# A change to a kernel

A Trainium2 kernel in Tile for eight cores. Each change is traced through the code before it is run; then its result is given, and at the end why.

## The inputs

From the reference program:

~~~python
kernel_name = 'mk_xattn_ffn_d1_seqx_r4_ccf8cf'
~~~

The reference program's inputs, by name, type and shape, before any split over the cores:

~~~text
x: bfloat16 [4, 512, 512]
ctx_1024: bfloat16 [4, 512, 256]
L0_xattn_in_proj_w: bfloat16 [512, 256]
L0_xattn_conv_w: bfloat16 [512, 4]
L0_xattn_conv_b: bfloat16 [512]
L0_xattn_x_proj_w: bfloat16 [48, 512]
L0_xattn_dt_proj_w: bfloat16 [512, 16]
L0_xattn_dt_proj_b: bfloat16 [512]
L0_xattn_A_log: bfloat16 [512, 16]
L0_xattn_D: bfloat16 [512]
L0_ffn_w_gate: bfloat16 [2048, 512]
L0_ffn_w_up: bfloat16 [2048, 512]
L0_ffn_w_down: bfloat16 [512, 2048]
~~~

## The kernel

This version passes the check below.

~~~python
import concourse.bass as bass
from concourse import mybir
F32 = mybir.dt.float32
BF = mybir.dt.bfloat16
AF = mybir.ActivationFunctionType
ALU = mybir.AluOpType
PSUM = bass.MemoryType.PSUM
P = 128
L = 512
NS = 16
CH = 128
NCH = L // CH
SEG = CH + 2
HN = 8
TOK = 64
EPS = 1e-5
GROUPS = [list(range(8))]
def input_shard_spec():
    bat = ("core_a", "core_b")
    all8 = ("core_a", "core_b", "hbm")
    return {
        "x": (bat, None, None),
        "ctx_1024": (bat, None, None),
        "L0_xattn_dt_proj_w": ("hbm", None),
        "L0_xattn_dt_proj_b": ("hbm",),
        "L0_xattn_A_log": ("hbm", None),
        "L0_xattn_D": ("hbm",),
        "L0_ffn_w_gate": (all8, None),
        "L0_ffn_w_up": (all8, None),
        "L0_ffn_w_down": (None, all8),
    }
def kernel(tc, ins, outs):
    nc = tc.nc
    V, S, G, T, SP = nc.vector, nc.scalar, nc.gpsimd, nc.tensor, nc.sync
    out = outs[0]
    from contextlib import ExitStack
    with ExitStack() as es:
        sb = es.enter_context(tc.tile_pool(name="sb", bufs=1))
        w1 = es.enter_context(tc.tile_pool(name="w1", bufs=2))
        pp = es.enter_context(tc.tile_pool(name="pp", bufs=3, space=PSUM))
        py = es.enter_context(tc.tile_pool(name="py", bufs=2, space=PSUM))
        pf = es.enter_context(tc.tile_pool(name="pf", bufs=1, space=PSUM))
        es.enter_context(tc.manual_schedule())
        pr_es = ExitStack()
        pr = pr_es.enter_context(tc.tile_pool(name="pr", bufs=1))
        def t(shape, dt, name):
            return sb.tile(shape, dt, name=name)
        def tp(shape, dt, name):
            return pr.tile(shape, dt, name=name)
        def flat(x):
            return x[:].rearrange("p a b -> p (a b)")
        wgT = t([P, 8, 4 * 256], BF, "wgT")
        wuT = t([P, 8, 4 * 256], BF, "wuT")
        wdT = t([P, 8, 2 * 512], BF, "wdT")
        wgs = t([P, 4, 256], BF, "wgs")
        wus = t([P, 4, 256], BF, "wus")
        wds = t([P, 2, 512], BF, "wds")
        xsend = [t([P, 8, 32], BF, f"xsend{c}") for c in range(NCH)]
        xrecv = [t([P, 8, 32], BF, f"xrecv{c}") for c in range(NCH)]
        osend = [t([P, 256], BF, f"osend{c}") for c in range(NCH)]
        orecv = [t([P, 8, 256], BF, f"orecv{c}") for c in range(NCH)]
        shared = [wgT[:], wuT[:], wdT[:]] + [a[:] for a in xrecv] + [a[:] for a in orecv]
        ctx_sb = tp([P, 4, 256], BF, "ctx_sb")
        W_sb = tp([P, 4, 256], BF, "W_sb")
        cw_sb = tp([P, 4, 4], BF, "cw_sb")
        cb_sb = tp([P, 4], BF, "cb_sb")
        xp_sb = tp([P, 512], BF, "xp_sb")
        dtw_sb = tp([P, 2, P], BF, "dtw_sb")
        al_sb = tp([P, 2, NS], BF, "al_sb")
        dtb_sb = tp([P, 2], BF, "dtb_sb")
        D_sb = tp([P, 2], BF, "D_sb")
        xz = tp([P, 2, L], BF, "xz")
        xc = t([P, 4, 256], BF, "xc")
        wg_sb = tp([P, 2, 512], BF, "wg_sb")
        wu_sb = tp([P, 2, 512], BF, "wu_sb")
        wd_sb = t([P, 4, 256], BF, "wd_sb")
        ctx_src = ins["ctx_1024"][0].rearrange("(lb p) d -> p lb d", p=P)
        ones = t([P, P], BF, "ones")
        onesd = t([P, P], BF, "onesd")
        ident = t([P, P], BF, "ident")
        V.memset(ones[:], 1.0)
        G.affine_select(
            out=ident[:], in_=ones[:], compare_op=ALU.is_equal, fill=0.0, base=0,
            pattern=[[-1, P]], channel_multiplier=1,
        )
        G.memset(xp_sb[:], 0.0)
        G.memset(dtw_sb[:], 0.0)
        S.preload_act_table_set("exp_and_others")
        SP.dma_start(out=W_sb[:], in_=ins["L0_xattn_in_proj_w"][:, :].rearrange("(et p) d -> p et d", p=P))
        SP.dma_start(out=cw_sb[:], in_=ins["L0_xattn_conv_w"][:, :].rearrange("(et p) k -> p et k", p=P))
        SP.dma_start(out=ctx_sb[:], in_=ctx_src)
        SP.dma_start(out=al_sb[:], in_=ins["L0_xattn_A_log"][:, :].rearrange("(et p) n -> p et n", p=P))
        SP.dma_start(out=wg_sb[:], in_=ins["L0_ffn_w_gate"][:, :].rearrange("(hb p) d -> p hb d", p=P))
        SP.dma_start(out=xp_sb[0:48, :], in_=ins["L0_xattn_x_proj_w"][:, :])
        SP.dma_start(out=cb_sb[:], in_=ins["L0_xattn_conv_b"][:].rearrange("(et p) -> p et", p=P))
        SP.dma_start(out=dtw_sb[:, :, 0:16], in_=ins["L0_xattn_dt_proj_w"][:, :].rearrange("(et p) r -> p et r", p=P))
        SP.dma_start(out=dtb_sb[:], in_=ins["L0_xattn_dt_proj_b"][:].rearrange("(et p) -> p et", p=P))
        hs = SP.snap(SP.partition_id() % 2)
        SP.dma_start(
            out=xz[:], in_=ins["x"][0][bass.ds(hs * 256, 256), :].rearrange("(et p) l -> p et l", p=P)
        )
        hv = V.snap(V.partition_id() % 2)
        SP.dma_start(out=wu_sb[:], in_=ins["L0_ffn_w_up"][:, :].rearrange("(hb p) d -> p hb d", p=P))
        SP.dma_start(out=wd_sb[:], in_=ins["L0_ffn_w_down"][:, :].rearrange("(db p) h -> p db h", p=P))
        SP.dma_start(out=D_sb[:], in_=ins["L0_xattn_D"][:].rearrange("(et p) -> p et", p=P))
        SP.dma_start(
            out=xc[:], in_=ins["x"][0][:, bass.ds(hs * 256, 256)].rearrange("(lb p) e -> p lb e", p=P)
        )
        nsem = 3 + 2 * NCH
        cc = es.enter_context(tc.collective(replica_groups=GROUPS, shared_outs=shared, sems=nsem))
        sems = list(cc.sems)
        def bcast(dst, src, sem, **kw):
            inc = cc.remote_dma_broadcast_einops(dst, src, remote_sem=sem, **kw)
            cc.wait_inc(sem, inc, acquire=[dst])
        V.memset(onesd[:], 1.0 / 512.0)
        nonesd = t([P, P], BF, "nonesd")
        V.memset(nonesd[:], -1.0 / 512.0)
        xin = tp([P, 4, 3 + L], BF, "xin")
        V.memset(xin[:, :, 0:3], 0.0)
        sel = tp([P, NS, P], BF, "sel")
        V.tensor_copy(sel[:], ident[:, 16:32].unsqueeze(2).to_broadcast([P, NS, P]))
        NAB = 4
        abuf = [t([P, HN, SEG], F32, f"abuf{i}") for i in range(NAB)]
        bbuf = [t([P, HN, SEG], BF, f"bbuf{i}") for i in range(NAB)]
        for i in range(NAB):
            G.memset(abuf[i][:, :, 0:2], 0.0)
            G.memset(bbuf[i][:, :, 0:2], 0.0)
        mhalf = t([P, 2], F32, "mhalf")
        G.memset(mhalf[:], -0.5)
        nb = [0]
        slots = [(pp, "pro"), (pp, "pro"), (pp, "pro"), (py, "y"), (py, "y"), (pf, "g"), (pf, "u"), (pf, "o")]
        def bank(shape, dt):
            pool, tag = slots[nb[0] % 8]
            nb[0] += 1
            return pool.tile(shape, dt, name="bk_" + tag, tag=tag)
        def transposes(blocks, ncols=1024):
            ps = bank([P, ncols], BF)
            for i, blk in enumerate(blocks):
                T.transpose(ps[:, i * P:(i + 1) * P], blk, ident[:])
            return ps
        ctxT = tp([P, 2, L], BF, "ctxT")
        WT = tp([P, 2, 512], BF, "WT")
        diagw = tp([P, 4, 4, P], BF, "diagw")
        xpT = tp([P, 4, P], BF, "xpT")
        dtT = tp([P, 256], BF, "dtT")
        u = t([P, 4, L], BF, "u")
        xdbl = t([P, L], BF, "xdbl")
        delta = t([P, 2, L], F32, "delta")
        du = t([P, 2, L], BF, "du")
        uown = t([P, 2, L], BF, "uown")
        Bbc = t([P, NCH, NS, CH], BF, "Bbc")
        Cbc = t([P, NCH, NS, CH], BF, "Cbc")
        bc_dram = nc.dram_tensor("bc_dram", [NCH, 32, CH], BF)
        HL = 256
        wps = bank([P, P], F32)
        for i in range(24):
            T.matmul(wps[:], ones[:], ones[:], start=True, stop=True)
        for e2 in range(2):
            ps = transposes([W_sb[:, et, db * P:(db + 1) * P] for db in range(2) for et in (2 * e2, 2 * e2 + 1)], 512)
            dst, src = WT[:, :, e2 * 256:e2 * 256 + 256], ps[:].rearrange("p (a b) -> p a b", a=2)
            if e2 == 0:
                S.copy(dst, src)
            else:
                V.tensor_copy(dst, src)
        for k in range(4):
            for et in range(2):
                V.tensor_scalar(diagw[:, et, k, :], ident[:], cw_sb[:, et, k:k + 1], None, ALU.mult)
            for et in range(2, 4):
                G.tensor_scalar(diagw[:, et, k, :], ident[:], cw_sb[:, et, k:k + 1], None, ALU.mult)
        for lh in range(2):
            ps = transposes([ctx_sb[:, lb, db * P:(db + 1) * P] for db in range(2) for lb in range(2 * lh, 2 * lh + 2)], 512)
            dst, src = ctxT[:, :, lh * 256:lh * 256 + 256], ps[:].rearrange("p (a b) -> p a b", a=2)
            if lh == 1:
                S.copy(dst, src)
            else:
                V.tensor_copy(dst, src)
        aexp = t([P, 2, NS], F32, "aexp")
        Aneg = t([P, 2, NS], F32, "Aneg")
        S.activation(aexp[:], al_sb[:], AF.Exp)
        G.tensor_scalar(Aneg[:], aexp[:], -1.0, None, ALU.mult)
        def inproj(l0):
            for e2 in range(2):
                ps = bank([P, 2, HL], F32)
                for e in range(2):
                    et = 2 * e2 + e
                    for db in range(2):
                        T.matmul(ps[:, e, :], WT[:, db, et * P:(et + 1) * P], ctxT[:, db, l0:l0 + HL], start=db == 0, stop=db == 1)
                dst = xin[:, 2 * e2:2 * e2 + 2, 3 + l0:3 + l0 + HL]
                if e2 == 1:
                    S.copy(dst, ps[:])
                else:
                    V.tensor_copy(dst, ps[:])
        cb_f = t([P, 4], F32, "cb_f")
        def conv(l0, e2):
            ps = bank([P, 2, HL], F32)
            for e in range(2):
                et = 2 * e2 + e
                for k in range(4):
                    T.matmul(ps[:, e, :], diagw[:, et, k, :], xin[:, et, l0 + k:l0 + k + HL], start=k == 0, stop=k == 3)
            for e in range(2):
                et = 2 * e2 + e
                S.activation(u[:, et, l0:l0 + HL], ps[:, e, :], AF.Silu, bias=cb_f[:, et:et + 1])
        inproj(0)
        S.preload_act_table_set("silu_and_others")
        V.tensor_copy(cb_f[:], cb_sb[:])
        ps = transposes([wg_sb[:, hb, db * P:(db + 1) * P] for db in range(4) for hb in range(2)])
        V.tensor_copy(flat(wgs), ps[:])
        bcast(wgT[:], flat(wgs), sems[0], repeat="R p f -> S p R f")
        inproj(256)
        ps = transposes([xp_sb[:, et * P:(et + 1) * P] for et in range(4)], 512)
        V.tensor_copy(flat(xpT), ps[:])
        ps = transposes([dtw_sb[:, et, :] for et in range(2)], 256)
        V.tensor_copy(dtT[:], ps[:])
        st = t([P, 2, 6], F32, "st")
        mv = t([P, 2, 2], F32, "mv")
        for et in range(2):
            V.bn_stats(st[:, et, :], xz[:, et, :])
        for et in range(2):
            V.bn_aggr(mv[:, et, :], st[:, et, :])
        ve = t([P, 2], F32, "ve")
        rstd = t([P, 2], F32, "rstd")
        V.tensor_scalar(ve[:], mv[:, :, 1], EPS, None, ALU.add)
        G.tensor_tensor(rstd[:], ve[:], mhalf[:, 0:2], ALU.pow)
        zt = tp([P, 2, L], BF, "zt")
        sz = t([P, 2, L], BF, "sz")
        dtb_f = t([P, 2], F32, "dtb_f")
        V.tensor_copy(dtb_f[:], dtb_sb[:])
        conv(0, 0)
        conv(0, 1)
        conv(256, 0)
        def xproj(l0):
            ps = bank([P, HL], F32)
            for et in range(4):
                T.matmul(ps[:], xpT[:, et, :], u[:, et, l0:l0 + HL], start=et == 0, stop=et == 3)
            V.tensor_copy(xdbl[:, l0:l0 + HL], ps[:])
        def bounce(src, c0):
            SP.dma_start(
                out=bc_dram[c0:c0 + 2, :, :].rearrange("c n l -> n c l"), in_=src.rearrange("n (c l) -> n c l", c=2),
            )
        def dtproj(l0):
            ps = bank([P, 2, HL], F32)
            for et in range(2):
                T.matmul(ps[:, et, :], dtT[:, et * P:(et + 1) * P], xdbl[:, l0:l0 + HL], start=True, stop=True)
            return ps
        def softplus(ps, l0):
            for et in range(2):
                S.activation(delta[:, et, l0:l0 + HL], ps[:, et, :], AF.Softplus, bias=dtb_f[:, et:et + 1])
        def own(l0):
            V.tensor_copy(uown[:, :, l0:l0 + HL], u[:, bass.ds(hv * 2, 2), l0:l0 + HL])
        def mkdu(l0):
            V.tensor_tensor(du[:, :, l0:l0 + HL], delta[:, :, l0:l0 + HL], uown[:, :, l0:l0 + HL], ALU.mult)
        def load_bc(c, which):
            if which == 0:
                SP.dma_start(out=Bbc[:, c, :, :], in_=bc_dram[c, 0:16, :].partition_broadcast(P))
            else:
                SP.dma_start(out=Cbc[:, c, :, :], in_=bc_dram[c, 16:32, :].partition_broadcast(P))
        xproj(0)
        bounce(xdbl[16:48, 0:256], 0)
        load_bc(0, 1)
        load_bc(1, 0)
        load_bc(1, 1)
        conv(256, 1)
        for et in range(2):
            V.tensor_scalar(zt[:, et, :], xz[:, et, :], mv[:, et, 0:1], rstd[:, et:et + 1], ALU.subtract, ALU.mult)
        S.activation(flat(sz), flat(zt), AF.Silu)
        S.preload_act_table_set("softplus")
        pe0 = dtproj(0)
        xproj(256)
        pe1 = dtproj(256)
        softplus(pe0, 0)
        softplus(pe1, 256)
        S.preload_act_table_set("exp_and_others")
        Bp = []
        for q in range(4):
            ps = bank([P, 4, CH], F32)
            for i in range(4):
                T.matmul(ps[:, i, :], sel[:, q * 4 + i, :], xdbl[:, 0:CH], start=True, stop=True)
            Bp.append(ps)
        own(0)
        own(256)
        ps = transposes([wu_sb[:, hb, db * P:(db + 1) * P] for db in range(4) for hb in range(2)])
        V.tensor_copy(flat(wus), ps[:])
        ps = transposes([wd_sb[:, db, hb * P:(hb + 1) * P] for hb in range(2) for db in range(4)])
        V.tensor_copy(flat(wds), ps[:])
        bcast(wuT[:], flat(wus), sems[1], repeat="R p f -> S p R f")
        bcast(wdT[:], flat(wds), sems[2], repeat="R p f -> S p R f")
        mkdu(0)
        diagD = t([P, 2, P], BF, "diagD")
        def exps(g):
            c, et, hf = g // 4, (g % 4) // 2, g % 2
            a = abuf[g % NAB]
            for n in range(HN):
                S.activation(
                    a[:, n, 2:], delta[:, et, c * CH:(c + 1) * CH], AF.Exp, scale=Aneg[:, et, hf * HN + n:hf * HN + n + 1]
                )
        def bmul(g):
            c, et, hf = g // 4, (g % 4) // 2, g % 2
            b = bbuf[g % NAB]
            dus = du[:, et, c * CH:(c + 1) * CH]
            if c == 0:
                for q in range(2):
                    V.tensor_tensor(
                        b[:, q * 4:q * 4 + 4, 2:], dus.unsqueeze(1).to_broadcast([P, 4, CH]), Bp[hf * 2 + q][:], ALU.mult,
                    )
            else:
                V.tensor_tensor(
                    b[:, :, 2:], dus.unsqueeze(1).to_broadcast([P, HN, CH]), Bbc[:, c, hf * HN:(hf + 1) * HN, :], ALU.mult,
                )
        exps(0)
        bmul(0)
        xT = t([P, 2, L], BF, "xT")
        ps = transposes([xc[:, lb, et * P:(et + 1) * P] for et in range(2) for lb in range(4)])
        V.tensor_copy(flat(xT), ps[:])
        for et in range(2):
            V.tensor_scalar(diagD[:, et, :], ident[:], D_sb[:, et:et + 1], None, ALU.mult)
        bmul(1)
        xd2 = t([P, HL], BF, "xd2")
        wgv = wgT[:].rearrange("p r (d h) -> p r d h", d=4)
        wuv = wuT[:].rearrange("p r (d h) -> p r d h", d=4)
        wdv = wdT[:].rearrange("p r (h d) -> p r h d", h=2)
        def rest():
            mkdu(256)
            G.tensor_copy(xd2[:], xdbl[:, 256:512])
            bounce(xd2[16:48, :], 2)
            for c in (2, 3):
                load_bc(c, 0)
                load_bc(c, 1)
            yield
        pr_es.close()
        wk = es.enter_context(tc.tile_pool(name="wk", bufs=2, reuse_waits="tile"))
        def ffn(c):
            last = c == NCH - 1
            r = xrecv[c]
            rv = r[:].rearrange("p (b h) (e t) -> p b h e t", h=2, e=2)
            def rt(i):
                return rv[:, :, i // 2, i % 2, :]
            yield
            xcp = pp.tile([P, 4, TOK], F32, name="xcp", tag="pro")
            for i in range(4):
                T.matmul(xcp[:, i, :], ident[:], rt(i), start=True, stop=False)
                for j in range(4):
                    T.matmul(xcp[:, i, :], nonesd[:], rt(j), start=False, stop=j == 3)
            yield
            sq = wk.tile([P, 4, TOK], BF, name="sq", tag="sq")
            S.activation(flat(sq), flat(xcp), AF.Square)
            xcn = wk.tile([P, 4, TOK], BF, name="xcn", tag="xcn")
            S.copy(flat(xcn), flat(xcp))
            var = pp.tile([P, TOK], F32, name="var", tag="pro")
            for i in range(4):
                T.matmul(var[0:TOK, 0:1], sq[:, i, :], onesd[:, 0:1], start=i == 0, stop=i == 3)
            yield
            vee = wk.tile([TOK, 1], F32, name="vee", tag="vee")
            V.tensor_scalar(vee[:], var[0:TOK, 0:1], EPS, None, ALU.add)
            rs = wk.tile([TOK, 1], F32, name="rs", tag="rs")
            G.tensor_tensor(rs[:], vee[:], mhalf[0:TOK, 0:1], ALU.pow)
            dg = wk.tile([TOK, TOK], BF, name="dg", tag="dg")
            G.tensor_scalar(dg[:], ident[0:TOK, 0:TOK], rs[:, 0:1], None, ALU.mult)
            rb = pp.tile([P, TOK], F32, name="rb", tag="pro")
            if not last:
                yield
            T.matmul(rb[:], ones[0:TOK, :], dg[:], start=True, stop=True)
            yield
            xn = wk.tile([P, 4, TOK], BF, name="xn", tag="xn")
            V.tensor_tensor(xn[:], xcn[:], rb[:].unsqueeze(1).to_broadcast([P, 4, TOK]), ALU.mult)
            gts = []
            def gate_up(q):
                g = pf.tile([P, 8, TOK], F32, name="g", tag="g")
                up = pf.tile([P, 8, TOK], F32, name="up", tag="u")
                for ps, wv in ((g, wgv), (up, wuv)):
                    for hb in range(8):
                        H = q * 8 + hb
                        for d in range(4):
                            T.matmul(ps[:, hb, :], wv[:, H // 2, d, (H % 2) * P:(H % 2 + 1) * P], xn[:, d, :], start=d == 0, stop=d == 3)
                return g, up
            def act(g, up):
                gt = wk.tile([P, 8 * TOK], BF, name="gated", tag="gated")
                gts.append(gt)
                if last:
                    sg = wk.tile([P, 8 * TOK], BF, name="sg", tag="sg")
                    S.activation(sg[:], flat(g), AF.Silu)
                    return sg, up, gt
                th = wk.tile([P, 8 * TOK], BF, name="fth", tag="fth")
                uc = wk.tile([P, 8 * TOK], BF, name="uc", tag="uc")
                S.activation(th[:], flat(g), AF.Tanh, scale=0.5)
                S.activation(uc[:], flat(up), AF.Copy, scale=0.5)
                return th, g, uc, gt
            def gated(ts):
                if last:
                    sg, up, gt = ts
                    V.tensor_tensor(gt[:], sg[:], flat(up), ALU.mult)
                    return
                th, g, uc, gt = ts
                sg = wk.tile([P, 8 * TOK], BF, name="sg", tag="sg")
                V.scalar_tensor_tensor(sg[:], th[:], 1.0, flat(g), ALU.add, ALU.mult)
                G.tensor_tensor(gt[:], sg[:], uc[:], ALU.mult)
            p0 = gate_up(0)
            if not last:
                yield
            t0 = act(*p0)
            if not last:
                yield
            gated(t0)
            p1 = gate_up(1)
            if not last:
                yield
            t1 = act(*p1)
            if not last:
                yield
            gated(t1)
            yield
            o = pf.tile([P, 4, TOK], F32, name="o", tag="o")
            for d in range(4):
                T.matmul(o[:, d, :], ident[:], rt(d), start=True, stop=False)
                for H in range(16):
                    T.matmul(o[:, d, :], wdv[:, H // 2, H % 2, d * P:(d + 1) * P], gts[H // 8][:, (H % 8) * TOK:(H % 8 + 1) * TOK], start=False, stop=H == 15)
            if not last:
                yield
            x3 = wk.tile([P, 4, TOK], BF, name="x3", tag="x3")
            S.copy(x3[:].rearrange("p (e h) k -> p h e k", h=2), o[:].rearrange("p (h e) k -> p h e k", h=2))
            tr = pp.tile([P, 256], BF, name="tr", tag="pro")
            for q in range(2):
                T.transpose(tr[:, q * P:(q + 1) * P], x3[:, 2 * q:2 * q + 2, :].rearrange("p a b -> p (a b)"), ident[:])
            if not last:
                yield
            S.copy(osend[c][:], tr[:])
            bcast(orecv[c][:], osend[c][:], sems[3 + NCH + c], repeat="R p f -> S p R f")
            for k in range(2):
                for b in range(4):
                    eng = S if last and b % 2 else SP
                    eng.dma_start(
                        out=out[b, c * CH:(c + 1) * CH, :].rearrange("(R t) (k d) -> t R k d", t=16, k=2)[:, :, k, :],
                        in_=orecv[c][k * 64 + b * 16:k * 64 + b * 16 + 16, :, :],
                    )
            yield
        NB = NCH * 4
        live = [rest()]
        def step():
            for gen in list(live):
                if next(gen, "end") == "end":
                    live.remove(gen)
        hcs = {}
        ys = {}
        def scan(g):
            c, et, hf = g // 4, (g % 4) // 2, g % 2
            a, b = abuf[g % NAB], bbuf[g % NAB]
            h = wk.tile([P, HN, SEG], BF, name="h", tag="h", bufs=4)
            V.tensor_tensor_scan(
                h[:].rearrange("p n s -> p (n s)"), a[:].rearrange("p n s -> p (n s)"),
                b[:].rearrange("p n s -> p (n s)"), 0.0, ALU.mult, ALU.add,
            )
            hc = wk.tile([P, HN, CH], BF, name="hc", tag="hc", bufs=3)
            eng = V if g == NB - 1 else G
            eng.tensor_tensor(hc[:], h[:, :, 2:], Cbc[:, c, hf * HN:(hf + 1) * HN, :], ALU.mult)
            hcs[g] = hc
            if c < NCH - 1:
                G.tensor_copy(b[:, :, 1], h[:, :, SEG - 1])
        def accum(g):
            c, et, hf = g // 4, (g % 4) // 2, g % 2
            l0, l1 = c * CH, (c + 1) * CH
            if hf == 0:
                ys[g // 2] = py.tile([P, CH], F32, name="y", tag="y")
            y = ys[g // 2]
            if hf == 0:
                T.matmul(y[:], diagD[:, et, :], uown[:, et, l0:l1], start=True, stop=False)
            hc = hcs.pop(g)
            for n in range(HN):
                T.matmul(y[:], ident[:], hc[:, n, :], start=False, stop=(hf == 1 and n == HN - 1))
            if hf == 1:
                gt = wk.tile([P, CH], BF, name="gt", tag="gt")
                V.tensor_tensor(gt[:], y[:], sz[:, et, l0:l1], ALU.mult)
                V.tensor_tensor(
                    xsend[c][:].rearrange("p s (e t) -> p s e t", e=2)[:, :, et, :],
                    gt[:].rearrange("p (s t) -> p s t", s=8),
                    xT[:, et, l0:l1].rearrange("p (s t) -> p s t", s=8), ALU.add,
                )
                if et == 1:
                    bcast(xrecv[c][:], xsend[c][:], sems[3 + c], rearrange="R p S f -> S p R f")
                    live.append(ffn(c))
        exps(1)
        for g in range(NB + 1):
            if g + 2 < NB:
                exps(g + 2)
            if g < NB:
                scan(g)
            if g >= 1:
                accum(g - 1)
            if g + 2 < NB:
                bmul(g + 2)
            step()
            if g >= NB - 4:
                step()
        S.preload_act_table_set("silu_and_others")
        while live:
            step()
~~~

## The check

Each version is built for the chip and then run in the instruction-level simulator with its race detector on. The run must end, and the outputs must be finite and agree with the reference within bounds. A version can fail by a data race, a semaphore race, a deadlock, NaN or inf, wrong values, a read of memory that it has not written, or a refusal by the build. The simulator fills memory that was never written with NaN and refuses most reads of bytes that still belong to an earlier tile. Tile gives a tile its slot at its first write; tiles of one tag take their slots in the order in which the code first writes them, while other ready work may be reordered; a deadlock over slots is found when the kernel is built. The race detector takes semaphore waits and drains, with what follows from them, as order. Queue order serves between TensorE's matmuls and transposes, except in the row-tile case below; on another engine it does not order a compute instruction's write after an earlier compute instruction's read, whatever the distance. It also counts as data races, when nothing orders them, two engines on one PSUM bank and 32-partition quadrant, reads included; two matmuls from different row tiles of one tiling mode into one bank and quadrant; and two Pool instructions in which different Q7 cores both read or both write the same 16 partitions, the cores being counted from each operand's start partition. A wait on an engine's compute instruction covers its earlier compute instructions. Most reads of SBUF or PSUM bytes last written under another tensor's name are refused, padding included.

## Change 1, to the kernel above

~~~diff
--- before.py
+++ after.py
@@ -57,8 +57,8 @@
         wds = t([P, 2, 512], BF, "wds")
         xsend = [t([P, 8, 32], BF, f"xsend{c}") for c in range(NCH)]
         xrecv = [t([P, 8, 32], BF, f"xrecv{c}") for c in range(NCH)]
-        osend = [t([P, 256], BF, f"osend{c}") for c in range(NCH)]
-        orecv = [t([P, 8, 256], BF, f"orecv{c}") for c in range(NCH)]
+        osend = [t([P, 256], BF, f"osend{c}") for c in range(NCH - 1)] + [t([TOK, 512], BF, "osend_l")]
+        orecv = [t([P, 8, 256], BF, f"orecv{c}") for c in range(NCH - 1)] + [t([TOK, 8, 512], BF, "orecv_l")]
         shared = [wgT[:], wuT[:], wdT[:]] + [a[:] for a in xrecv] + [a[:] for a in orecv]
         ctx_sb = tp([P, 4, 256], BF, "ctx_sb")
         W_sb = tp([P, 4, 256], BF, "W_sb")
@@ -113,12 +113,12 @@
             inc = cc.remote_dma_broadcast_einops(dst, src, remote_sem=sem, **kw)
             cc.wait_inc(sem, inc, acquire=[dst])
         V.memset(onesd[:], 1.0 / 512.0)
+        epst = t([P, 1], F32, "epst")
+        V.memset(epst[:], EPS)
         nonesd = t([P, P], BF, "nonesd")
         V.memset(nonesd[:], -1.0 / 512.0)
         xin = tp([P, 4, 3 + L], BF, "xin")
         V.memset(xin[:, :, 0:3], 0.0)
-        sel = tp([P, NS, P], BF, "sel")
-        V.tensor_copy(sel[:], ident[:, 16:32].unsqueeze(2).to_broadcast([P, NS, P]))
         NAB = 4
         abuf = [t([P, HN, SEG], F32, f"abuf{i}") for i in range(NAB)]
         bbuf = [t([P, HN, SEG], BF, f"bbuf{i}") for i in range(NAB)]
@@ -153,7 +153,7 @@
         bc_dram = nc.dram_tensor("bc_dram", [NCH, 32, CH], BF)
         HL = 256
         wps = bank([P, P], F32)
-        for i in range(24):
+        for i in range(26):
             T.matmul(wps[:], ones[:], ones[:], start=True, stop=True)
         for e2 in range(2):
             ps = transposes([W_sb[:, et, db * P:(db + 1) * P] for db in range(2) for et in (2 * e2, 2 * e2 + 1)], 512)
@@ -162,11 +162,6 @@
                 S.copy(dst, src)
             else:
                 V.tensor_copy(dst, src)
-        for k in range(4):
-            for et in range(2):
-                V.tensor_scalar(diagw[:, et, k, :], ident[:], cw_sb[:, et, k:k + 1], None, ALU.mult)
-            for et in range(2, 4):
-                G.tensor_scalar(diagw[:, et, k, :], ident[:], cw_sb[:, et, k:k + 1], None, ALU.mult)
         for lh in range(2):
             ps = transposes([ctx_sb[:, lb, db * P:(db + 1) * P] for db in range(2) for lb in range(2 * lh, 2 * lh + 2)], 512)
             dst, src = ctxT[:, :, lh * 256:lh * 256 + 256], ps[:].rearrange("p (a b) -> p a b", a=2)
@@ -174,6 +169,12 @@
                 S.copy(dst, src)
             else:
                 V.tensor_copy(dst, src)
+        def taps(eng, et):
+            for k in range(4):
+                eng.tensor_scalar(diagw[:, et, k, :], ident[:], cw_sb[:, et, k:k + 1], None, ALU.mult)
+        taps(V, 0)
+        taps(V, 1)
+        taps(G, 3)
         aexp = t([P, 2, NS], F32, "aexp")
         Aneg = t([P, 2, NS], F32, "Aneg")
         S.activation(aexp[:], al_sb[:], AF.Exp)
@@ -186,7 +187,7 @@
                     for db in range(2):
                         T.matmul(ps[:, e, :], WT[:, db, et * P:(et + 1) * P], ctxT[:, db, l0:l0 + HL], start=db == 0, stop=db == 1)
                 dst = xin[:, 2 * e2:2 * e2 + 2, 3 + l0:3 + l0 + HL]
-                if e2 == 1:
+                if e2 == 0:
                     S.copy(dst, ps[:])
                 else:
                     V.tensor_copy(dst, ps[:])
@@ -201,12 +202,13 @@
                 et = 2 * e2 + e
                 S.activation(u[:, et, l0:l0 + HL], ps[:, e, :], AF.Silu, bias=cb_f[:, et:et + 1])
         inproj(0)
+        taps(V, 2)
+        inproj(256)
         S.preload_act_table_set("silu_and_others")
         V.tensor_copy(cb_f[:], cb_sb[:])
         ps = transposes([wg_sb[:, hb, db * P:(db + 1) * P] for db in range(4) for hb in range(2)])
         V.tensor_copy(flat(wgs), ps[:])
         bcast(wgT[:], flat(wgs), sems[0], repeat="R p f -> S p R f")
-        inproj(256)
         ps = transposes([xp_sb[:, et * P:(et + 1) * P] for et in range(4)], 512)
         V.tensor_copy(flat(xpT), ps[:])
         ps = transposes([dtw_sb[:, et, :] for et in range(2)], 256)
@@ -254,15 +256,16 @@
                 SP.dma_start(out=Bbc[:, c, :, :], in_=bc_dram[c, 0:16, :].partition_broadcast(P))
             else:
                 SP.dma_start(out=Cbc[:, c, :, :], in_=bc_dram[c, 16:32, :].partition_broadcast(P))
+        for et in range(2):
+            V.tensor_scalar(zt[:, et, :], xz[:, et, :], mv[:, et, 0:1], rstd[:, et:et + 1], ALU.subtract, ALU.mult)
         xproj(0)
         bounce(xdbl[16:48, 0:256], 0)
+        load_bc(0, 0)
         load_bc(0, 1)
         load_bc(1, 0)
         load_bc(1, 1)
+        S.activation(flat(sz), flat(zt), AF.Silu)
         conv(256, 1)
-        for et in range(2):
-            V.tensor_scalar(zt[:, et, :], xz[:, et, :], mv[:, et, 0:1], rstd[:, et:et + 1], ALU.subtract, ALU.mult)
-        S.activation(flat(sz), flat(zt), AF.Silu)
         S.preload_act_table_set("softplus")
         pe0 = dtproj(0)
         xproj(256)
@@ -270,22 +273,9 @@
         softplus(pe0, 0)
         softplus(pe1, 256)
         S.preload_act_table_set("exp_and_others")
-        Bp = []
-        for q in range(4):
-            ps = bank([P, 4, CH], F32)
-            for i in range(4):
-                T.matmul(ps[:, i, :], sel[:, q * 4 + i, :], xdbl[:, 0:CH], start=True, stop=True)
-            Bp.append(ps)
         own(0)
         own(256)
-        ps = transposes([wu_sb[:, hb, db * P:(db + 1) * P] for db in range(4) for hb in range(2)])
-        V.tensor_copy(flat(wus), ps[:])
-        ps = transposes([wd_sb[:, db, hb * P:(hb + 1) * P] for hb in range(2) for db in range(4)])
-        V.tensor_copy(flat(wds), ps[:])
-        bcast(wuT[:], flat(wus), sems[1], repeat="R p f -> S p R f")
-        bcast(wdT[:], flat(wds), sems[2], repeat="R p f -> S p R f")
         mkdu(0)
-        diagD = t([P, 2, P], BF, "diagD")
         def exps(g):
             c, et, hf = g // 4, (g % 4) // 2, g % 2
             a = abuf[g % NAB]
@@ -297,29 +287,31 @@
             c, et, hf = g // 4, (g % 4) // 2, g % 2
             b = bbuf[g % NAB]
             dus = du[:, et, c * CH:(c + 1) * CH]
-            if c == 0:
-                for q in range(2):
-                    V.tensor_tensor(
-                        b[:, q * 4:q * 4 + 4, 2:], dus.unsqueeze(1).to_broadcast([P, 4, CH]), Bp[hf * 2 + q][:], ALU.mult,
-                    )
-            else:
-                V.tensor_tensor(
-                    b[:, :, 2:], dus.unsqueeze(1).to_broadcast([P, HN, CH]), Bbc[:, c, hf * HN:(hf + 1) * HN, :], ALU.mult,
-                )
+            V.tensor_tensor(
+                b[:, :, 2:], dus.unsqueeze(1).to_broadcast([P, HN, CH]), Bbc[:, c, hf * HN:(hf + 1) * HN, :], ALU.mult,
+            )
         exps(0)
+        exps(1)
+        ps = transposes([wu_sb[:, hb, db * P:(db + 1) * P] for db in range(4) for hb in range(2)])
+        V.tensor_copy(flat(wus), ps[:])
+        ps = transposes([wd_sb[:, db, hb * P:(hb + 1) * P] for hb in range(2) for db in range(4)])
+        V.tensor_copy(flat(wds), ps[:])
+        bcast(wuT[:], flat(wus), sems[1], repeat="R p f -> S p R f")
+        bcast(wdT[:], flat(wds), sems[2], repeat="R p f -> S p R f")
+        mkdu(256)
         bmul(0)
+        bmul(1)
         xT = t([P, 2, L], BF, "xT")
-        ps = transposes([xc[:, lb, et * P:(et + 1) * P] for et in range(2) for lb in range(4)])
-        V.tensor_copy(flat(xT), ps[:])
-        for et in range(2):
-            V.tensor_scalar(diagD[:, et, :], ident[:], D_sb[:, et:et + 1], None, ALU.mult)
-        bmul(1)
         xd2 = t([P, HL], BF, "xd2")
+        diagD = t([P, 2, P], BF, "diagD")
         wgv = wgT[:].rearrange("p r (d h) -> p r d h", d=4)
         wuv = wuT[:].rearrange("p r (d h) -> p r d h", d=4)
         wdv = wdT[:].rearrange("p r (h d) -> p r h d", h=2)
         def rest():
-            mkdu(256)
+            ps = transposes([xc[:, lb, et * P:(et + 1) * P] for et in range(2) for lb in range(4)])
+            V.tensor_copy(flat(xT), ps[:])
+            for et in range(2):
+                V.tensor_scalar(diagD[:, et, :], ident[:], D_sb[:, et:et + 1], None, ALU.mult)
             G.tensor_copy(xd2[:], xdbl[:, 256:512])
             bounce(xd2[16:48, :], 2)
             for c in (2, 3):
@@ -328,116 +320,151 @@
             yield
         pr_es.close()
         wk = es.enter_context(tc.tile_pool(name="wk", bufs=2, reuse_waits="tile"))
+        def centred(r):
+            def rt(i):
+                return r[:].rearrange("p (b i) t -> p b i t", i=2).rearrange("p b h (e t) -> p b (h e) t", e=2)[:, :, i, :]
+            xcp = pp.tile([P, 4, 4, 16], F32, name="xcp", tag="pro")
+            T.matmul(xcp[:], ident[:], flat(r), start=True, stop=False)
+            for j in range(4):
+                T.matmul(xcp[:], nonesd[:], rt(j).unsqueeze(2).to_broadcast([P, 4, 4, 16]), start=False, stop=j == 3)
+            return xcp
+        def f3(x):
+            return x[:].rearrange("p a b c -> p (a b c)")
+        def squares(xcp):
+            sq = wk.tile([P, 4, TOK], BF, name="sq", tag="sq")
+            S.activation(sq[:].rearrange("p d (b t) -> p b d t", b=4), xcp[:], AF.Square)
+            xcn = wk.tile([P, 4, 4, 16], BF, name="xcn", tag="xcn")
+            S.copy(f3(xcn), f3(xcp))
+            return sq, xcn
+        def proj(ps, wv, xn, blocks):
+            for i, H in enumerate(blocks):
+                for d in range(4):
+                    T.matmul(ps[:, i, :], wv[:, H // 2, d, (H % 2) * P:(H % 2 + 1) * P], xn[:, :, d, :], start=d == 0, stop=d == 3)
+        def down(o, gt, blocks, first, last):
+            for i, H in enumerate(blocks):
+                for d in range(4):
+                    T.matmul(
+                        o[:, :, d, :], wdv[:, H // 2, H % 2, d * P:(d + 1) * P], gt[:, i * TOK:(i + 1) * TOK],
+                        start=False, stop=last and i == len(blocks) - 1,
+                    )
+        def residual(o, r):
+            T.matmul(o[:], ident[:], flat(r), start=True, stop=False)
         def ffn(c):
-            last = c == NCH - 1
-            r = xrecv[c]
-            rv = r[:].rearrange("p (b h) (e t) -> p b h e t", h=2, e=2)
-            def rt(i):
-                return rv[:, :, i // 2, i % 2, :]
-            yield
-            xcp = pp.tile([P, 4, TOK], F32, name="xcp", tag="pro")
-            for i in range(4):
-                T.matmul(xcp[:, i, :], ident[:], rt(i), start=True, stop=False)
-                for j in range(4):
-                    T.matmul(xcp[:, i, :], nonesd[:], rt(j), start=False, stop=j == 3)
-            yield
-            sq = wk.tile([P, 4, TOK], BF, name="sq", tag="sq")
-            S.activation(flat(sq), flat(xcp), AF.Square)
-            xcn = wk.tile([P, 4, TOK], BF, name="xcn", tag="xcn")
-            S.copy(flat(xcn), flat(xcp))
+            xcp = centred(xrecv[c])
+            yield
+            sq, xcn = squares(xcp)
             var = pp.tile([P, TOK], F32, name="var", tag="pro")
             for i in range(4):
                 T.matmul(var[0:TOK, 0:1], sq[:, i, :], onesd[:, 0:1], start=i == 0, stop=i == 3)
             yield
             vee = wk.tile([TOK, 1], F32, name="vee", tag="vee")
             V.tensor_scalar(vee[:], var[0:TOK, 0:1], EPS, None, ALU.add)
+            yield
             rs = wk.tile([TOK, 1], F32, name="rs", tag="rs")
             G.tensor_tensor(rs[:], vee[:], mhalf[0:TOK, 0:1], ALU.pow)
             dg = wk.tile([TOK, TOK], BF, name="dg", tag="dg")
             G.tensor_scalar(dg[:], ident[0:TOK, 0:TOK], rs[:, 0:1], None, ALU.mult)
+            yield
             rb = pp.tile([P, TOK], F32, name="rb", tag="pro")
-            if not last:
+            T.matmul(rb[:], ones[0:TOK, :], dg[:], start=True, stop=True)
+            xn = wk.tile([P, 4, 4, 16], BF, name="xn", tag="xn")
+            V.tensor_tensor(xn[:], xcn[:], rb[:].rearrange("p (b t) -> p b t", b=4).unsqueeze(2).to_broadcast([P, 4, 4, 16]), ALU.mult)
+            gts = []
+            o = None
+            for q in range(2):
+                blocks = range(8 * q, 8 * q + 8)
+                g = pf.tile([P, 8, TOK], F32, name="g", tag="g")
+                proj(g, wgv, xn, blocks)
                 yield
-            T.matmul(rb[:], ones[0:TOK, :], dg[:], start=True, stop=True)
-            yield
-            xn = wk.tile([P, 4, TOK], BF, name="xn", tag="xn")
-            V.tensor_tensor(xn[:], xcn[:], rb[:].unsqueeze(1).to_broadcast([P, 4, TOK]), ALU.mult)
-            gts = []
-            def gate_up(q):
-                g = pf.tile([P, 8, TOK], F32, name="g", tag="g")
                 up = pf.tile([P, 8, TOK], F32, name="up", tag="u")
-                for ps, wv in ((g, wgv), (up, wuv)):
-                    for hb in range(8):
-                        H = q * 8 + hb
-                        for d in range(4):
-                            T.matmul(ps[:, hb, :], wv[:, H // 2, d, (H % 2) * P:(H % 2 + 1) * P], xn[:, d, :], start=d == 0, stop=d == 3)
-                return g, up
-            def act(g, up):
-                gt = wk.tile([P, 8 * TOK], BF, name="gated", tag="gated")
-                gts.append(gt)
-                if last:
-                    sg = wk.tile([P, 8 * TOK], BF, name="sg", tag="sg")
-                    S.activation(sg[:], flat(g), AF.Silu)
-                    return sg, up, gt
+                proj(up, wuv, xn, blocks)
                 th = wk.tile([P, 8 * TOK], BF, name="fth", tag="fth")
+                S.activation(th[:], flat(g), AF.Tanh, scale=0.5)
+                yield
                 uc = wk.tile([P, 8 * TOK], BF, name="uc", tag="uc")
-                S.activation(th[:], flat(g), AF.Tanh, scale=0.5)
                 S.activation(uc[:], flat(up), AF.Copy, scale=0.5)
-                return th, g, uc, gt
-            def gated(ts):
-                if last:
-                    sg, up, gt = ts
-                    V.tensor_tensor(gt[:], sg[:], flat(up), ALU.mult)
-                    return
-                th, g, uc, gt = ts
                 sg = wk.tile([P, 8 * TOK], BF, name="sg", tag="sg")
                 V.scalar_tensor_tensor(sg[:], th[:], 1.0, flat(g), ALU.add, ALU.mult)
+                gt = wk.tile([P, 8 * TOK], BF, name="gated", tag="gated")
                 G.tensor_tensor(gt[:], sg[:], uc[:], ALU.mult)
-            p0 = gate_up(0)
-            if not last:
-                yield
-            t0 = act(*p0)
-            if not last:
-                yield
-            gated(t0)
-            p1 = gate_up(1)
-            if not last:
-                yield
-            t1 = act(*p1)
-            if not last:
-                yield
-            gated(t1)
-            yield
-            o = pf.tile([P, 4, TOK], F32, name="o", tag="o")
-            for d in range(4):
-                T.matmul(o[:, d, :], ident[:], rt(d), start=True, stop=False)
-                for H in range(16):
-                    T.matmul(o[:, d, :], wdv[:, H // 2, H % 2, d * P:(d + 1) * P], gts[H // 8][:, (H % 8) * TOK:(H % 8 + 1) * TOK], start=False, stop=H == 15)
-            if not last:
-                yield
-            x3 = wk.tile([P, 4, TOK], BF, name="x3", tag="x3")
-            S.copy(x3[:].rearrange("p (e h) k -> p h e k", h=2), o[:].rearrange("p (h e) k -> p h e k", h=2))
+                gts.append(gt)
+            o = pf.tile([P, 4, 4, 16], F32, name="o", tag="o")
+            residual(o, xrecv[c])
+            down(o, gts[0], range(8), True, False)
+            yield
+            down(o, gts[1], range(8, 16), False, True)
+            yield
+            x3 = wk.tile([P, 4, 4, 16], BF, name="x3", tag="x3")
+            S.copy(f3(x3), f3(o))
             tr = pp.tile([P, 256], BF, name="tr", tag="pro")
             for q in range(2):
-                T.transpose(tr[:, q * P:(q + 1) * P], x3[:, 2 * q:2 * q + 2, :].rearrange("p a b -> p (a b)"), ident[:])
-            if not last:
-                yield
+                T.transpose(tr[:, q * P:(q + 1) * P], x3[:, :, q::2, :].rearrange("p b h t -> p h b t"), ident[:])
+            yield
             S.copy(osend[c][:], tr[:])
             bcast(orecv[c][:], osend[c][:], sems[3 + NCH + c], repeat="R p f -> S p R f")
             for k in range(2):
                 for b in range(4):
-                    eng = S if last and b % 2 else SP
-                    eng.dma_start(
+                    SP.dma_start(
                         out=out[b, c * CH:(c + 1) * CH, :].rearrange("(R t) (k d) -> t R k d", t=16, k=2)[:, :, k, :],
                         in_=orecv[c][k * 64 + b * 16:k * 64 + b * 16 + 16, :, :],
                     )
+        def ffn_last(c):
+            S.preload_act_table_set("natural_log_exp_and_others")
+            xcp = centred(xrecv[c])
+            yield
+            sq, xcn = squares(xcp)
+            var = pp.tile([P, TOK], F32, name="var", tag="pro")
+            for i in range(4):
+                T.matmul(var[:], onesd[:], sq[:, i, :], start=i == 0, stop=i == 3)
+            lv = wk.tile([P, TOK], F32, name="lv", tag="lv", bufs=1)
+            S.activation(lv[:], var[:], AF.Ln, bias=epst[:, 0:1])
+            rs = wk.tile([P, TOK], F32, name="rsl", tag="rsl", bufs=1)
+            S.activation(rs[:], lv[:], AF.Exp, scale=-0.5)
+            S.preload_act_table_set("silu_and_others")
+            xn = wk.tile([P, 4, 4, 16], BF, name="xn", tag="xn")
+            V.tensor_tensor(xn[:], xcn[:], rs[:].rearrange("p (b t) -> p b t", b=4).unsqueeze(2).to_broadcast([P, 4, 4, 16]), ALU.mult)
+            yield
+            o = pf.tile([P, 4, 4, 16], F32, name="o", tag="o")
+            residual(o, xrecv[c])
+            gts = []
+            for q in range(4):
+                blocks = range(4 * q, 4 * q + 4)
+                g = pf.tile([P, 4, TOK], F32, name="g", tag="g") if q % 2 == 0 else py.tile([P, 4, TOK], F32, name="gy", tag="y")
+                proj(g, wgv, xn, blocks)
+                up = pf.tile([P, 4, TOK], F32, name="up", tag="u") if q % 2 == 0 else py.tile([P, 4, TOK], F32, name="uy", tag="y")
+                proj(up, wuv, xn, blocks)
+                sg = wk.tile([P, 4 * TOK], BF, name="sgl", tag="sgl")
+                S.activation(sg[:], flat(g), AF.Silu)
+                gt = wk.tile([P, 4 * TOK], BF, name="gtl", tag="gtl", bufs=4)
+                V.tensor_tensor(gt[:], sg[:], flat(up), ALU.mult)
+                gts.append(gt)
+                if q >= 1:
+                    down(o, gts[q - 1], range(4 * q - 4, 4 * q), q == 1, False)
+            down(o, gts[3], range(12, 16), False, True)
+            x3 = wk.tile([P, 4, 4, 16], BF, name="x3", tag="x3")
+            S.copy(x3[:, 0:2], o[:, 0:2])
+            V.tensor_copy(x3[:, 2:4], o[:, 2:4])
+            tr = pp.tile([P, 512], BF, name="tr", tag="pro")
+            for d in range(4):
+                T.transpose(tr[0:TOK, d * P:(d + 1) * P], x3[:, :, d, :], ident[:])
+            S.copy(osend[c][:, 0:256], tr[0:TOK, 0:256])
+            V.tensor_copy(osend[c][:, 256:512], tr[0:TOK, 256:512])
+            bcast(orecv[c][:], osend[c][:], sems[3 + NCH + c], repeat="R p f -> S p R f")
+            for b in range(4):
+                eng = S if b % 2 else SP
+                eng.dma_start(
+                    out=out[b, c * CH:(c + 1) * CH, :].rearrange("(R t) d -> t R d", t=16),
+                    in_=orecv[c][b * 16:b * 16 + 16, :, :],
+                )
             yield
         NB = NCH * 4
         live = [rest()]
-        def step():
+        def step(n=1):
             for gen in list(live):
-                if next(gen, "end") == "end":
-                    live.remove(gen)
+                for _ in range(n):
+                    if next(gen, "end") == "end":
+                        live.remove(gen)
+                        break
         hcs = {}
         ys = {}
         def scan(g):
@@ -449,7 +476,7 @@
                 b[:].rearrange("p n s -> p (n s)"), 0.0, ALU.mult, ALU.add,
             )
             hc = wk.tile([P, HN, CH], BF, name="hc", tag="hc", bufs=3)
-            eng = V if g == NB - 1 else G
+            eng = V if g % 4 == 3 else G
             eng.tensor_tensor(hc[:], h[:, :, 2:], Cbc[:, c, hf * HN:(hf + 1) * HN, :], ALU.mult)
             hcs[g] = hc
             if c < NCH - 1:
@@ -465,30 +492,51 @@
             hc = hcs.pop(g)
             for n in range(HN):
                 T.matmul(y[:], ident[:], hc[:, n, :], start=False, stop=(hf == 1 and n == HN - 1))
-            if hf == 1:
-                gt = wk.tile([P, CH], BF, name="gt", tag="gt")
-                V.tensor_tensor(gt[:], y[:], sz[:, et, l0:l1], ALU.mult)
-                V.tensor_tensor(
-                    xsend[c][:].rearrange("p s (e t) -> p s e t", e=2)[:, :, et, :],
-                    gt[:].rearrange("p (s t) -> p s t", s=8),
-                    xT[:, et, l0:l1].rearrange("p (s t) -> p s t", s=8), ALU.add,
-                )
-                if et == 1:
-                    bcast(xrecv[c][:], xsend[c][:], sems[3 + c], rearrange="R p S f -> S p R f")
-                    live.append(ffn(c))
-        exps(1)
-        for g in range(NB + 1):
+        def gate(g):
+            c, et, hf = g // 4, (g % 4) // 2, g % 2
+            l0, l1 = c * CH, (c + 1) * CH
+            y = ys.pop(g // 2)
+            gt = wk.tile([P, CH], BF, name="gt", tag="gt")
+            V.tensor_tensor(gt[:], y[:], sz[:, et, l0:l1], ALU.mult)
+            V.tensor_tensor(
+                xsend[c][:].rearrange("p s (e t) -> p s e t", e=2)[:, :, et, :],
+                gt[:].rearrange("p (s t) -> p s t", s=8),
+                xT[:, et, l0:l1].rearrange("p (s t) -> p s t", s=8), ALU.add,
+            )
+            if et == 1:
+                bcast(xrecv[c][:], xsend[c][:], sems[3 + c], rearrange="R p S f -> S p R f")
+                if c < NCH - 1:
+                    start[g + 2] = ffn(c)
+        start = {}
+        for g in range(NB):
             if g + 2 < NB:
                 exps(g + 2)
-            if g < NB:
-                scan(g)
+            step()
+            scan(g)
+            if g in start:
+                live.append(start.pop(g))
+            step()
             if g >= 1:
                 accum(g - 1)
+            if g % 4 == 3:
+                gate(g - 2)
+            if g % 4 == 0 and g > 0:
+                gate(g - 1)
             if g + 2 < NB:
                 bmul(g + 2)
+        accum(NB - 1)
+        gate(NB - 1)
+        f2, f3 = live[-1], ffn_last(NCH - 1)
+        while len(live) > 1:
             step()
-            if g >= NB - 4:
-                step()
-        S.preload_act_table_set("silu_and_others")
-        while live:
-            step()
+        next(f2)
+        next(f2)
+        next(f2)
+        next(f2, None)
+        next(f3)
+        next(f2, None)
+        next(f3)
+        for _ in f2:
+            pass
+        for _ in f3:
+            pass
~~~

### Trace

1. The hunks in order.
 - `osend`/`orecv`: the last chunk becomes `[64, 512]` and `[64, 8, 512]`.
 - `epst` is added; `sel` is removed.
 - Warm-up matmuls go from 24 to 26.
 - The diagonal taps move into `taps`; the `inproj` copy engines swap; `inproj(256)` moves earlier.
 - `zt` and `sz` move, and `load_bc(0, 0)` is added.
 - `Bp` and its banks go; `bmul` reads `Bbc` for every chunk.
 - `exps(1)`, the `wu`/`wd` transposes and `mkdu(256)` move.
 - The `xT` and `diagD` work moves into `rest()`.
 - The FFN is rewritten as `centred`, `f3`, `squares`, `proj`, `down`, `residual`, `ffn` and `ffn_last`.
 - `step` takes a count; `scan` picks V for g%4==3; `gate` is split from `accum`.
 - The final loop is driven by hand with `f2` and `f3`.

2. Last-chunk buffers. `orecv_l` takes 8*512*2 = 8192 bytes per partition, against 4096 before, and `osend_l` takes 1024 against 512. `epst` adds a few bytes (padded at most to 128). `shared` lists all of `orecv`, the new tile included. The broadcast `"R p f -> S p R f"` has p=64, f=512, which matches the destination `[64, 8, 512]`. `sel` (16*128*2 = 4096 bytes) leaves the `pr` pool. The growth is small.

3. Taps. Do all four `et` get written before `conv`? `taps(V, 0)`, `taps(V, 1)`, `taps(G, 3)`, then `taps(V, 2)` after `inproj(0)`. `conv(0, 0)` reads et 0 and 1, `conv(0, 1)` reads 2 and 3; all come later in the code. The range is covered.

4. `Bbc` chunk 0. `bmul(0)` reads `Bbc[:, 0, 0:8, :]`. Its writer is the new `load_bc(0, 0)`, after `bounce(xdbl[16:48, 0:256], 0)`, which fills `bc_dram` chunks 0 and 1. Rows 0:16 are B and 16:32 are C, as for the other chunks. `zt` reads `mv` and `rstd`, both written above it. These closures hold.

5. `bank` rotation. Eight slots span three pools: three `pp`, two `py`, three `pf`. Removing four `Bp` banks shifts which tag each later call gets, but each bank's copy follows directly in code, `pe0` and `pe1` being read by `softplus` before any reuse of their slots: pe0, xproj and pe1 take three successive places. No circular demand appears there.

6. `rest()` after `pr_es.close()`. It now runs at the first `step()` in the g=0 trip, after the close. Among its operands, `xc` is `t`, `ident` is `t`, `xT` and `diagD` are `t`. But `V.tensor_scalar(diagD[:, et, :], ident[:], D_sb[:, et:et + 1], ...)` reads `D_sb = tp([P, 2], BF, "D_sb")`, a tile of the closed pool `pr`. In the previous code this read came before the close. Pool `wk` is opened right after and may take the same bytes. Whether the builder refuses this read outright, or lets the bytes pass to a `wk` tile, is not in the printed lines; it is a possible fault, not a settled one.

7. Main loop. `start[g + 2] = ffn(c)` is set in `gate` at g=4, 8, 12 with argument g-1 = 3, 7, 11, so the keys are 5, 9, 13. The pop in trips 5, 9 and 13 follows `scan(g)`. So `ffn(2)` joins `live` at g=13. `ys.pop(g // 2)`: at g=3 `gate(1)` pops key 0; at g=4 `gate(3)` pops key 1, after `accum(3)`. After the loop `gate(15)`, behind `accum(15)`, pops key 7, and `gate(13)` at g=15 pops key 6. The bookkeeping is consistent. In `gate` at c=3, no `ffn` is started. Does `live[-1]` exist as `ffn(2)`? It was advanced once in trip 13 and twice each in trips 14 and 15, five times in all. Its advances stop at: centred, squares, vee, dg, (q=0: two), (q=1: two), down, down, transpose, end; twelve in all. It is alive, so `live[-1]` is `ffn(2)`.

8. The names. `def f3(x): return x[:].rearrange("p a b c -> p (a b c)")` stands at the body level of `kernel`, beside `squares` and `ffn`. Later, at the same level, stands `f2, f3 = live[-1], ffn_last(NCH - 1)`. Is this the same variable? Both are in function `kernel`; a `with` block opens no scope. `squares`, `ffn` and `ffn_last` assign no `f3` of their own, so they read the one variable of `kernel` when they run. After the assignment `f3` is a generator object.

9. Who calls `f3(...)` after it? The earlier generators, such as `ffn(0)` and `ffn(1)`, called it before the rebinding, as far as they had got. After it:
 - `while len(live) > 1: step()` may advance `ffn(1)` or `ffn(2)`.
 - The first `next(f3)` runs `ffn_last` to its first yield: the preload and `centred(xrecv[c])`, which does not use `f3`.
 - The second `next(f3)` enters `squares(xcp)`, whose line `S.copy(f3(xcn), f3(xcp))` calls a generator. That is a Python TypeError.
 - `ffn(2)` has the same line form, `S.copy(f3(x3), f3(o))`, between its tenth and eleventh yields. At five advances plus the `next(f2)` calls (four, then a fifth after the first `next(f3)`) it reaches ten, and goes further if the `while` loop also advanced it.

 On every path `f3` is called, at the latest inside `ffn_last`. No line rebinds it to the function.

10. Operand legality in `ffn_last`. `var` is a full `[P, TOK]` float32, `lv` and `rs` are written before being read, and `tr` is `[P, 512]` BF, 1024 bytes, within a bank. `gtl` has four buffers for four tiles. `y`-tag use by `gy` and `uy` comes after the last `gate`. Nothing here is met before the failure of step 9.

11. Weighing. The rebinding of `f3` fails while the kernel function is being traced, before any schedule or simulation exists, on every run. The `D_sb` read after its pool closed comes earlier in the trace and may itself be refused; if it is only a hazard on bytes, it would need the simulator to show it, which is not reached. The forecast is that the kernel does not build.

Verdict before the run: the build refuses it (chance of passing: 3 in 100).

### Result

The version was refused by the build.

~~~text
AssertionError: matmul: the stationary operand (lhsT) lowers to [[256, 128], [32, 2], [64, 4], [1, 16]], which must be a [K, M] pattern with exactly one free dimension (got 4 dims including the partition dim); slice or rearrange lhsT so its free dims merge (the compiler back end: "RHS AP can only have one free dimension")
~~~

## Why change 1 failed

Another version passed the same check. Against the failing version (the hunks that bear on the fault; 2 others are left out):

~~~diff
--- before.py
+++ after.py
@@ -394,11 +394,14 @@
             yield
             down(o, gts[1], range(8, 16), False, True)
             yield
-            x3 = wk.tile([P, 4, 4, 16], BF, name="x3", tag="x3")
-            S.copy(f3(x3), f3(o))
+            x3 = wk.tile([P, 4, TOK], BF, name="x3", tag="x3")
+            for h in range(2):
+                S.copy(
+                    x3[:, h::2, :].rearrange("p e (b t) -> p e b t", b=4), o[:, :, 2 * h:2 * h + 2, :].rearrange("p b e t -> p e b t"),
+                )
             tr = pp.tile([P, 256], BF, name="tr", tag="pro")
             for q in range(2):
-                T.transpose(tr[:, q * P:(q + 1) * P], x3[:, :, q::2, :].rearrange("p b h t -> p h b t"), ident[:])
+                T.transpose(tr[:, q * P:(q + 1) * P], x3[:, 2 * q:2 * q + 2, :].rearrange("p a k -> p (a k)"), ident[:])
             yield
             S.copy(osend[c][:], tr[:])
             bcast(orecv[c][:], osend[c][:], sems[3 + NCH + c], repeat="R p f -> S p R f")
@@ -441,12 +444,14 @@
                 if q >= 1:
                     down(o, gts[q - 1], range(4 * q - 4, 4 * q), q == 1, False)
             down(o, gts[3], range(12, 16), False, True)
-            x3 = wk.tile([P, 4, 4, 16], BF, name="x3", tag="x3")
-            S.copy(x3[:, 0:2], o[:, 0:2])
-            V.tensor_copy(x3[:, 2:4], o[:, 2:4])
+            x3 = wk.tile([P, 4, TOK], BF, name="x3", tag="x3")
+            xv = x3[:].rearrange("p d (b t) -> p d b t", b=4)
+            ov = o[:].rearrange("p b d t -> p d b t")
+            S.copy(xv[:, 0:2], ov[:, 0:2])
+            V.tensor_copy(xv[:, 2:4], ov[:, 2:4])
             tr = pp.tile([P, 512], BF, name="tr", tag="pro")
             for d in range(4):
-                T.transpose(tr[0:TOK, d * P:(d + 1) * P], x3[:, :, d, :], ident[:])
+                T.transpose(tr[0:TOK, d * P:(d + 1) * P], x3[:, d, :], ident[:])
             S.copy(osend[c][:, 0:256], tr[0:TOK, 0:256])
             V.tensor_copy(osend[c][:, 256:512], tr[0:TOK, 256:512])
             bcast(orecv[c][:], osend[c][:], sems[3 + NCH + c], repeat="R p f -> S p R f")
~~~

The refused call is in `ffn`: `T.transpose(tr[:, q * P:(q + 1) * P], x3[:, :, q::2, :].rearrange("p b h t -> p h b t"), ident[:])`. There `x3` is `[P, 4, 4, 16]`, so its steps are 256 per partition row, 64 for b, 16 for d and 1 for t. Taking `q::2` gives h a step of 32 and a count of 2. After the rearrange the pattern is `[[256, 128], [32, 2], [64, 4], [1, 16]]`, exactly what the message prints. The three free dims do not merge: b would have to step 16 to join t but steps 64, and h would have to step 256 to join b but steps 32. The transposed data is the stationary operand, and the message's rule allows it one free dimension.

`ffn(0)` is appended in trip 5 and advanced once there, then twice a trip, so its eleventh advance, the one that issues the transposes, falls in trip 10. That is before `f2, f3 = live[-1], ffn_last(NCH - 1)`.

The repair gives `x3` the shape `[P, 4, TOK]`, lets the `S.copy` lines do the reordering, and transposes `x3[:, 2 * q:2 * q + 2, :]`, one contiguous run of 128. The old passing kernel had this form. `ffn_last` had the same fault, since `x3[:, :, d, :]` keeps steps 64 and 1; `x3[:, d, :]` removes it. Block order is unchanged (`x3[2q+h]` from `o` block 2h+q), so this is a cure.

On a chip. The build refuses this version, so no program exists and nothing reaches a chip.

The trace in hindsight. The outcome was reached by a wrong cause. Steps 8, 9 and 11 blamed the rebinding of `f3`, a real second fault that the build never reached; the printed hunks of the repair drop only the `f3` call in `ffn`, and since that version passes, the call in `squares` must be mended in the hunks left out.

Step 9 passes over `ffn(0)` with "as far as they had got", but its eleventh advance, in trip 10, meets the refused transpose. Its "may advance `ffn(1)`" is false: `ffn(1)`, appended in trip 9, would get its twelfth advance at the first `step()` of trip 15, end there and be removed, so the `while` loop would make no trip. Step 11's "on every run" is false, as this run stopped earlier. Step 10 checked `tr` but not the strided `x3` operand.

Step 6's doubt over `D_sb` is settled in part: `rest()` issues that read in trip 0 and this run went on to the transpose of trip 10, so the builder does not refuse the call where it is written. No printed hunk of the passing version touches the read, but two hunks are left out.

To carry over. When a tile's layout is changed ahead of a TensorE transpose, write out the step and count pairs of the transposed slice: it is the stationary operand, and its free dims must merge into one.
